# soften_collect, layer 0: building the one-hot tiles of the aggregation matmuls moves from the vector engine to the scalar engine

A Trainium2 kernel in raw Bass, reviewed for correctness before it was run.

## The reference

~~~python
import numpy as np
import jax
import jax.numpy as jnp
def _softmax(x, axis=-1):
    return jax.nn.softmax(x, axis=axis)
def _gelu(x):
    return jax.nn.gelu(x, approximate=True)
def _silu(x):
    return jax.nn.silu(x)
def _sigmoid(x):
    return jax.nn.sigmoid(x)
def _layernorm(x, axis=-1, eps=1e-05):
    m = jnp.mean(x, axis=axis, keepdims=True)
    v = jnp.var(x, axis=axis, keepdims=True)
    return (x - m) / jnp.sqrt(v + eps)
def _scatter_add(tgt, idx, src, axis=0):
    return tgt.at[idx].add(src)
def _segment_sum(src, seg, n):
    return jax.ops.segment_sum(src, seg, n)
kernel_name = 'mk_gnn_resnorm_d1_gnn_r8_e66906'
def setup_inputs(seed: int=0):
    np.random.seed(seed)
    _w = jnp.asarray
    def _rec_inputs():
        import jax
        import jax.numpy as jnp
        _gk = jax.random.key(seed)
        x = -6.415e-05 + 1 * jax.random.normal(jax.random.fold_in(_gk, 1), (2500, 512), jnp.float32)
        src = jax.random.randint(jax.random.fold_in(_gk, 2), (40000,), 0, 2500, jnp.int32)
        dst = jax.random.randint(jax.random.fold_in(_gk, 3), (40000,), 0, 2500, jnp.int32)
        _o = jnp.argsort(dst, stable=True)
        src = src[_o]
        dst = dst[_o]
        edge_type_10 = jax.random.randint(jax.random.fold_in(_gk, 12), (40000,), 0, 10, jnp.int32)
        edge_weight = 0.000747931 + 0.998196 * jax.random.normal(jax.random.fold_in(_gk, 13), (40000,), jnp.float32)
        return (x, src, dst, edge_type_10, edge_weight)
    x, src, dst, edge_type_10, edge_weight = _rec_inputs()
    def _L0_gnn_setup():
        import jax, jax.numpy as jnp
        import numpy as np
        N, E, H, D, C, L = (2500, 40000, 8, 64, 512, 2)
        def layer_norm(x, g, b, eps=1e-05):
            mu = x.mean(-1, keepdims=True)
            var = ((x - mu) ** 2).mean(-1, keepdims=True)
            return (x - mu) / jnp.sqrt(var + eps) * g + b
        key = jax.random.key(seed)
        ks = jax.random.split(key, 14)
        s = 0.02
        x = jax.random.normal(ks[0], (N, C), jnp.float32)
        edge_index = jax.random.randint(ks[1], (2, E), 0, N, jnp.int32)
        edge_type = jax.random.randint(ks[2], (E,), 0, 10, jnp.int32)
        edge_repre = jax.random.normal(ks[3], (E,), jnp.float32)
        Wq = jax.random.normal(ks[4], (L, C, C), jnp.float32) * s
        Wk = jax.random.normal(ks[5], (L, C, C), jnp.float32) * s
        Wv = jax.random.normal(ks[6], (L, C, C), jnp.float32) * s
        Ws = jax.random.normal(ks[7], (L, C, C), jnp.float32) * s
        bq = jnp.zeros((L, C), jnp.float32)
        bk = jnp.zeros((L, C), jnp.float32)
        bv = jnp.zeros((L, C), jnp.float32)
        bs = jnp.zeros((L, C), jnp.float32)
        W1 = jax.random.normal(ks[8], (C, 2 * C), jnp.float32) * s
        b1 = jnp.zeros((2 * C,), jnp.float32)
        W2 = jax.random.normal(ks[9], (2 * C, C), jnp.float32) * s
        b2 = jnp.zeros((C,), jnp.float32)
        ln_g = jnp.ones((C,), jnp.float32)
        ln_b = jnp.zeros((C,), jnp.float32)
        return {'x': x, 'edge_index': edge_index, 'edge_type': edge_type, 'edge_repre': edge_repre, 'Wq': Wq, 'bq': bq, 'Wk': Wk, 'bk': bk, 'Wv': Wv, 'bv': bv, 'Ws': Ws, 'bs': bs, 'W1': W1, 'b1': b1, 'W2': W2, 'b2': b2, 'ln_g': ln_g, 'ln_b': ln_b}
    _L0_gnn_all = _L0_gnn_setup()
    _L0_gnn_in = {k: v for k, v in _L0_gnn_all.items() if k in ('Wq', 'bq', 'Wk', 'bk', 'Wv', 'bv', 'Ws', 'bs', 'W1', 'b1', 'W2', 'b2', 'ln_g', 'ln_b')}
    del _L0_gnn_all
    return {'x': x, 'src': src, 'dst': dst, 'edge_type_10': edge_type_10, 'edge_weight': edge_weight, 'L0_gnn_Wq': _L0_gnn_in['Wq'], 'L0_gnn_bq': _L0_gnn_in['bq'], 'L0_gnn_Wk': _L0_gnn_in['Wk'], 'L0_gnn_bk': _L0_gnn_in['bk'], 'L0_gnn_Wv': _L0_gnn_in['Wv'], 'L0_gnn_bv': _L0_gnn_in['bv'], 'L0_gnn_Ws': _L0_gnn_in['Ws'], 'L0_gnn_bs': _L0_gnn_in['bs'], 'L0_gnn_W1': _L0_gnn_in['W1'], 'L0_gnn_b1': _L0_gnn_in['b1'], 'L0_gnn_W2': _L0_gnn_in['W2'], 'L0_gnn_b2': _L0_gnn_in['b2'], 'L0_gnn_ln_g': _L0_gnn_in['ln_g'], 'L0_gnn_ln_b': _L0_gnn_in['ln_b']}
def reference(x, src, dst, edge_type_10, edge_weight, L0_gnn_Wq, L0_gnn_bq, L0_gnn_Wk, L0_gnn_bk, L0_gnn_Wv, L0_gnn_bv, L0_gnn_Ws, L0_gnn_bs, L0_gnn_W1, L0_gnn_b1, L0_gnn_W2, L0_gnn_b2, L0_gnn_ln_g, L0_gnn_ln_b):
    import jax
    import jax.numpy as jnp
    def _L0_gnn_ref(x, edge_index, edge_type, edge_repre, Wq, bq, Wk, bk, Wv, bv, Ws, bs, W1, b1, W2, b2, ln_g, ln_b):
        import jax, jax.numpy as jnp
        import numpy as np
        N, E, H, D, C, L = (2500, 40000, 8, 64, 512, 2)
        def layer_norm(x, g, b, eps=1e-05):
            mu = x.mean(-1, keepdims=True)
            var = ((x - mu) ** 2).mean(-1, keepdims=True)
            return (x - mu) / jnp.sqrt(var + eps) * g + b
        src, dst = (edge_index[0], edge_index[1])
        enc = x
        scale = 1.0 / jnp.sqrt(jnp.float32(D))
        for l in range(L):
            q = (x @ Wq[l] + bq[l]).reshape(N, H, D)
            k = (x @ Wk[l] + bk[l]).reshape(N, H, D)
            v = (x @ Wv[l] + bv[l]).reshape(N, H, D)
            a = (q[dst] * k[src]).sum(-1) * scale
            amax = jax.ops.segment_max(a, dst, num_segments=N)
            amax = jnp.where(jnp.isfinite(amax), amax, 0.0)
            e = jnp.exp(a - amax[dst])
            denom = jax.ops.segment_sum(e, dst, num_segments=N)
            alpha = e / (denom[dst] + 1e-16)
            agg = jax.ops.segment_sum(alpha[:, :, None] * v[src], dst, num_segments=N).reshape(N, C)
            x = agg + (x @ Ws[l] + bs[l]) + enc
        x = layer_norm(x, ln_g, ln_b)
        x = jax.nn.relu(x @ W1 + b1) @ W2 + b2 + x
        x = layer_norm(x, ln_g, ln_b)
        return x + enc
    edge_index = jnp.stack([src, dst])
    x = _layernorm(x + _L0_gnn_ref(x, edge_index, edge_type_10, edge_weight, L0_gnn_Wq, L0_gnn_bq, L0_gnn_Wk, L0_gnn_bk, L0_gnn_Wv, L0_gnn_bv, L0_gnn_Ws, L0_gnn_bs, L0_gnn_W1, L0_gnn_b1, L0_gnn_W2, L0_gnn_b2, L0_gnn_ln_g, L0_gnn_ln_b), axis=-1)
    return x
_drawn_inputs = setup_inputs
def setup_inputs(seed=0):
    import zlib
    import numpy as np
    out = dict(_drawn_inputs(seed))
    spreads = {'L0_gnn_bq': (0.0, 0.8),
     'L0_gnn_bk': (0.0, 0.8),
     'L0_gnn_bv': (0.0, 0.1),
     'L0_gnn_bs': (0.0, 0.1),
     'L0_gnn_b1': (0.0, 0.542),
     'L0_gnn_b2': (0.0, 0.1),
     'L0_gnn_ln_g': (1.0, 0.2),
     'L0_gnn_ln_b': (0.0, 0.1)}
    factors = {'L0_gnn_Wq': 5.039, 'L0_gnn_Wk': 4.929}
    for name, (base, spread) in spreads.items():
        noise = np.random.default_rng([zlib.crc32(name.encode()), seed]).standard_normal(out[name].shape)
        drawn = base * np.exp(spread * noise) if base else spread * noise
        out[name] = jnp.asarray(drawn.astype(out[name].dtype))
    for name, factor in factors.items():
        out[name] = (out[name] * factor).astype(out[name].dtype)
    return out
~~~

## The kernel before

This version passed the check below.

Parts that the change does not touch are left out, as marked.

~~~python
import concourse.bass as bass
from concourse import mybir
from contextlib import ExitStack
F32 = mybir.dt.float32
F32R = mybir.dt.float32r
U8 = mybir.dt.uint8
BF16 = mybir.dt.bfloat16
I32 = mybir.dt.int32
ALU = mybir.AluOpType
ACT = mybir.ActivationFunctionType
AX = mybir.AxisListType
P = 128
NODES, EDGES, C, HEADS, LAYERS = 2500, 40000, 512, 8, 2
HID = 2 * C
D = C // HEADS
KC = C // P
FC = HID // P
BLOCKS = -(-NODES // P)
ROWS = BLOCKS * P
TPS = 2
SE = TPS * P
EDGE_ROWS = -(-EDGES // SE)
FINE_ROWS = -(-EDGES // P)
FINE = FINE_ROWS + BLOCKS - 1
FINE_GROUPS = -(-FINE // P)
FINE_TABLE = FINE_GROUPS * P
SCORE_STEPS = -(-FINE // TPS)
STEPS = SCORE_STEPS
TILES = STEPS * TPS
CHUNKS = P // HEADS
CT = -(-FINE // CHUNKS)
SCORED = CT * CHUNKS
SLOTS = CT * P
HALF = 8
TAIL = SCORE_STEPS % HALF
BODY = 2 * HALF
USES = BODY + 1
HALVES = -(-STEPS // HALF)
LISTED = HALVES * HALF
MIXED = -(-STEPS // BODY)
LONE = BLOCKS + BLOCKS % 2
RING, V_RING = HALF, BODY
EARLY = HALF
assert EARLY * TPS * C == 2 * 2 * KC * C
PRODS = 2
EVS = 4
HOT_STEPS, HOTS = 2, 4
PAIR = HOT_STEPS * SE
AGG = C + HEADS
XS = 4
LOCALS = 4
BIASES = 4
KEY_BIAS = slice(96, 98)
NONE = 255
OUTS = 3
SIDE = 3 * KC + 1
PER_STEP = -(-OUTS * SIDE // HALF)
BIG = 1e30
PAD_DST = 1 << 20
EPS = 1e-5
assert TILES == FINE and LISTED * TPS <= SCORED and LONE // TPS <= STEPS // BODY
assert SCORED <= FINE_TABLE and SCORED == -(-SCORE_STEPS // HALF) * HALF * TPS
Q_BY = 5
# ... lines 64 to 66 left out
class Phase:
    def __init__(self, nc, stack, tag):
        self.nc, self.stack, self.tag, self.sems = nc, stack, tag, []
    def sb(self, name, shape, dt=F32):
        return self.stack.enter_context(self.nc.sbuf_tensor(f"{self.tag}_{name}", shape, dt))
    def ps(self, name, shape):
        return self.stack.enter_context(self.nc.psum_tensor(f"{self.tag}_{name}", shape, F32))
    def sem(self, name):
        self.sems.append(self.nc.alloc_semaphore(f"{self.tag}_{name}"))
# ... lines 76 to 79 left out
def chain(eng, sem):
    count = [0]
    def link(ins):
        count[0] += 1
        ins.then_inc(sem, 1)
        eng.wait_ge(sem, count[0])
    return link
# ... lines 87 to 118 left out
def first_keys(nc, k):
    with ExitStack() as stack:
        ph = Phase(nc, stack, "keys0")
        KS = 4
# ... lines 123 to 149 left out
        WHAT, OWNERS = (4, 3), (2 * BLOCKS, BLOCKS)
# ... lines 151 to 176 left out
        QUART = 512 // P
        QUARTS = -(-CT // QUART)
# ... lines 179 to 200 left out
        TABLES_AT, KEYS_AT, ENDS_AT, STEPS_AT = 8, 12, 15, 16
# ... lines 202 to 209 left out
        MIXED_GROUP = P // TPS // BODY
# ... lines 211 to 214 left out
        with nc.Block() as block:
# ... lines 216 to 287 left out
            def _(pe):
# ... lines 289 to 346 left out
                for b in range(1, BLOCKS):
# ... lines 348 to 353 left out
                    if b == 1:
                        pe.wait_ge(counted, 1)
                        nc.tensor.matmul(small[:, 0:BLOCKS + 1], k.ones[:], count[:], start=True, stop=True).then_inc(summed, 1)
                    if b == TABLES_AT:
                        turn_tables()
# ... lines 359 to 426 left out
            def _(dve):
# ... lines 428 to 452 left out
                SHIFT = P.bit_length() - 1
                def sizes():
                    dve.wait_ge(summed, 1)
                    link(v.tensor_copy(start[:], small[:, 0:BLOCKS + 1]))
                    v.tensor_copy(start_i[:], start[:])
# ... lines 458 to 683 left out
        ph.give_back()
def side_product(nc, out, xt, w, bias, ones, c, n):
    if c == KC:
        return nc.tensor.matmul(out, ones, bias, start=False, stop=True)
    a, b = ((0, 0), (0, 1), (1, 0))[n]
    return nc.tensor.matmul(out, xt[:, a, c, :], w[b][:, c, :], start=c == 0 and n == 0, stop=False)
def gather_rows(nc, k, pool, table, rows, sources, index, held, first_index, wait_index, asked, arrived, rows_used, used, steps, begun=0):
# ... lines 691 to 695 left out
    pool.wait_ge(first_index, 1)
    def gather_half(half, turn, times, n_steps=HALF):
        wait_index(half, turn, times)
        for s in range(n_steps):
# ... lines 700 to 702 left out
            for t in range(TPS):
                at = bass.IndirectOffsetOnAxis(ap=index[:, turn, s * TPS + t:s * TPS + t + 1], axis=0)
                nc.gpsimd.indirect_dma_start(rows[:, slot, t, :], None, table, at).then_inc(arrived[slot], 16)
    for turn in range(begun, turns if begun else 0):
        gather_half(turn, turn, 0)
# ... lines 708 to 714 left out
def score(nc, k, layer):
    with ExitStack() as stack:
# ... lines 717 to 725 left out
        if later:
            with ExitStack() as early:
                early.enter_context(nc.sbuf_tensor("score_pad", [P, BLOCKS * 2 * C - 2 * KC * C], F32))
                w_raw = early.enter_context(nc.sbuf_tensor("score_w_raw", [P, 2, KC, C], F32))
# ... lines 730 to 752 left out
        FULL = (BLOCKS - 1) // 2
        PAIRS = HALF // HOT_STEPS
        assert FULL * 2 + 1 == BLOCKS - 1 and SCORE_STEPS == BLOCKS * HALF + TAIL and TAIL % HOT_STEPS == 0 and 2 < TAIL < HALF
        with nc.Block() as block:
# ... lines 757 to 768 left out
            def _(sp):
                def load_local(pair, slot):
                    sp.dma_start(local[:, slot, :], k.local_d[bass.ds(sp.snap(pair * PAIR), PAIR)].partition_broadcast(P)
                                 ).then_inc(local_in[slot], 16)
                def first_node(place):
                    return sp.snap(sp.value_load(k.order_row[0:1, bass.ds(place, 1)], min_val=0, max_val=BLOCKS - 1) * P)
# ... lines 775 to 777 left out
                def load_base(node):
                    sp.dma_start(skip[:], k.x[bass.ds(node, P), :]).then_inc(base_in, 16)
                def store_skip(half, place):
                    node = first_node(place)
                    sp.wait_ge(skip_done, half + 1)
                    sp.dma_start(k.skip_d[layer][bass.ds(node, P), :], skip[:]).then_inc(skip_stored, 16)
                def locals_of(half, slots):
                    for i in slots:
                        sp.wait_ge(hot_ready, PAIRS * half + i + 1)
                        load_local(PAIRS * half + i + LOCALS, i)
                def run_half(half, q, skip_before, place, next_place, now_base):
# ... lines 789 to 801 left out
                    if place is not None:
                        node = first_node(place)
                        sp.wait_ge(v_done, half + 2)
                        sp.dma_start(k.v_d[bass.ds(node, P), :], v_out[:]).then_inc(v_stored, 16)
                def load_matrix(i):
                    sp.dma_start(w_raw[:, i], matrices[i][layer].rearrange("(c p) n -> p c n", p=P)).then_inc(w_raw_in[i], 16)
# ... lines 808 to 824 left out
                sp.wait_ge(v_done, 2)
                sp.dma_start(k.v_d[bass.ds(node, P), :], v_out[:]).then_inc(v_stored, 16)
                run_half(1, 1, 1, 2, 3, True)
                with sp.Fori(1, FULL) as it:
# ... lines 829 to 838 left out
            def _(pe):
                pe.sem_inc(q_ready, RING)
                def product(item, u, half):
# ... lines 842 to 855 left out
                    if i == SIDE - 1:
                        ins.then_inc(done, 1)
                def body(it, sides):
                    for h in range(len(sides)):
# ... lines 860 to 862 left out
                        for s in range(HALF if len(sides) == 2 else TAIL):
# ... lines 864 to 866 left out
                            if s % HOT_STEPS == 0:
                                pe.wait_ge(hot_ready, PAIRS * half + s // HOT_STEPS + 1)
                            if s == Q_BY and sides[h] == "all":
                                pe.wait_ge(q_split, half + 2)
# ... lines 871 to 894 left out
            def _(dve):
# ... lines 896 to 922 left out
                def weight_low(i):
                    dve.wait_ge(w_hi, i + 1)
                    nc.vector.tensor_tensor(split_at[i][1][:], w_raw[:, i], split_at[i][0][:].bitcast(F32), ALU.subtract
                                            ).then_inc(w_lo, 1)
                def body(it, sides, weights=False):
                    for h in range(len(sides)):
                        half = 2 * it + h
# ... lines 930 to 957 left out
            def _(act):
# ... lines 959 to 961 left out
                def take_v(half):
                    act.wait_ge(v_product, half + 1)
                    act.wait_ge(v_stored, 16 * (half + 1))
                    nc.scalar.activation(v_out[:], new_v[:], ACT.Copy).then_inc(v_done, 1)
                def one_hot(pair, part, slot, times):
                    act.wait_ge(local_in[part], 16 * times)
                    nc.scalar.activation(hot[:, slot, :], local[:, part, :], ACT.Square, bias=k.iota_col[:, 0:1], scale=-1.0
                                         ).then_inc(squared, 1)
                    act.wait_ge(squared, pair + 1)
                    nc.scalar.activation(hot[:, slot, :], hot[:, slot, :].bitcast(F32), ACT.Relu, bias=k.ones[:, 0:1], scale=-1.0
                                         ).then_inc(hot_ready, 1)
                def weight_high(i):
                    act.wait_ge(w_raw_in[i], 16)
# ... lines 975 to 980 left out
                else:
                    act.wait_ge(k.marks_out, 16 * 3)
                def body(it, sides, weights=False):
                    ends = len(sides) == 1
                    for s in range(TAIL if ends else BODY):
# ... lines 986 to 1004 left out
def soften_collect(nc, k, layer):
    more = layer + 1 < LAYERS
    with ExitStack() as stack:
        ph = Phase(nc, stack, f"coll{layer}")
# ... lines 1009 to 1014 left out
        TURNS = 2 * V_RING // HALF
        index = ph.sb("index", [P, TURNS, HALF * TPS], I32)
        with ExitStack() as early:
            others = [early.enter_context(nc.sbuf_tensor(f"coll{layer}_others{i}", [P, SLOTS], BF16)) for i in range(2)]
        hot = ph.sb("hot", [P, HOTS, HOT_STEPS * TPS, P])
        ev = ph.sb("ev", [P, EVS, TPS, AGG])
        e_now = ph.sb("e_now", [P, 2, HALF * TPS, HEADS])
        assert HOTS * HOT_STEPS * TPS * P + EVS * TPS * AGG + 2 * HALF * TPS * HEADS >= 2 * SLOTS
        local_now = ph.sb("local_now", [P, TILES])
        order_up = ph.sb("order_up", [1, BLOCKS], I32)
        inv = ph.sb("inv", [P, HEADS])
        minus_ident = ph.sb("minus_ident", [P, P])
        with ExitStack() as early:
            fresh, fwd, bwd = (early.enter_context(nc.sbuf_tensor(f"coll{layer}_{n}", [P, w], dt))
                               for n, w, dt in (("fresh", SLOTS + 2, BF16), ("fwd", SLOTS, F32), ("bwd", SLOTS, F32)))
        if more:
            w_k = [ph.sb(f"w_k_{part}", [P, KC, C], F32R) for part in ("hi", "lo")]
            with ExitStack() as once:
                raw = once.enter_context(nc.sbuf_tensor("coll_raw", [P, 2, KC // 2, C], F32))
                rows_raw = once.enter_context(nc.sbuf_tensor("coll_rows_raw", [BIASES, C], F32))
                rows_hi, rows_lo = (once.enter_context(nc.sbuf_tensor(f"coll_rows_{part}", [BIASES, C], F32R)) for part in ("hi", "lo"))
# ... lines 1036 to 1041 left out
            bias_rows = (k.bq, k.bv, k.bs, k.bk)
        banks = ph.ps("banks", [P, 8, 512])
        flat_banks = banks[:].rearrange("p b n -> p (b n)")
        big, small, cols = flat_banks[:, 0:6 * 512], banks[:, 6, 0:2 * P], banks[:, 6, 2 * P:2 * P + 2]
        n_sums = 2 if more else 3
        sums = [banks[:, 2 * i:2 * i + 2, 0:AGG // 2] for i in range(n_sums)]
        sum_slots = [u % n_sums for u in range(USES)]
        def uses_since(u):
            return next(d for d in range(1, USES + 1) if sum_slots[(u - d) % USES] == sum_slots[u])
        def uses_before(half):
            return USES * (half // 2) + half % 2 * (HALF + 1)
        out_ps, xt_ps = [banks[:, 4, :], banks[:, 5, :]], banks[:, 6, :]
        e_ps = banks[:, 7, 0:2 * HALF * TPS * HEADS].rearrange("p (u t h) -> p u t h", u=2, h=HEADS)
        iota_ps = banks[:, 7, 512 - P:512]
        sorted_out, turned, minus_known = ph.sem("sorted_out"), ph.sem("turned"), ph.sem("minus_known")
        PIECES = (range(0, 8), range(8, CT))
        ends_ready, ends_turned = ph.sem("ends_ready"), ph.sem("ends_turned")
        carry_ready, carry_turned = ph.sem("carry_ready"), ph.sem("carry_turned")
        first_met, max_known, others_in = ph.sem("first_met"), ph.sem("max_known"), ph.sem("others_in")
        less_max, raised, back, steps = ph.sem("less_max"), ph.sem("raised"), ph.sem("back"), ph.sem("steps")
        e_known, cleared, fresh_in = ph.sem("e_known"), ph.sem("cleared"), ph.sem("fresh_in")
        gathered_before = [layer * -(-(STEPS - r) // V_RING) for r in range(V_RING)]
        first_index = ph.sem("first_index")
        index_in = [ph.sem(f"index_in{i}") for i in range(TURNS)]
        asked = ph.sem("asked")
        tables_up = ph.sem("tables_up")
        hot_ready, ev_dve, ev_act = ph.sem("hot_ready"), ph.sem("ev_dve"), ph.sem("ev_act")
        summed, added = ph.sem("summed"), ph.sem("added")
        e_taken, e_placed = ph.sem("e_taken"), ph.sem("e_placed")
        if more:
            raw_in = [ph.sem("raw_in0"), ph.sem("raw_in1")]
            w_hi, w_lo = ph.sem("w_hi"), ph.sem("w_lo")
            rows_in, rows_high, rows_split, rows_put = (ph.sem(n) for n in ("rows_in", "rows_high", "rows_split", "rows_put"))
            skip_in, x_steps, x_ready, x_turned = (ph.sem(n) for n in ("skip_in", "x_steps", "x_ready", "x_turned"))
            hi_ready, lo_ready, product, k_taken = (ph.sem(n) for n in ("hi_ready", "lo_ready", "product", "k_taken"))
            xt_stored, k_stored = ([ph.sem(f"{n}{u}") for u in range(2)] for n in ("xt_stored", "k_stored"))
        LOOPS = STEPS // BODY
        LAST_STEPS = STEPS % BODY
        READY = 2
        assert HALVES == 2 * LOOPS + 1 == BLOCKS - 1 + READY and LAST_STEPS < HALF and LAST_STEPS % HOT_STEPS == 0
        def steps_by(j, lone):
            pure = (j + 1) * (TILES - lone) // (BLOCKS * TPS)
            return pure + next(n for n in range(lone // TPS + 1) if n == lone // TPS or BODY * n - n >= pure)
        assert all(steps_by(j, lone) <= HALF * (j + READY) for j in range(BLOCKS - 1) for lone in range(0, LONE + 1, TPS))
        assert all(BODY * (j // 2) < HALF * (j + READY) for j in range(BLOCKS))
        scores = k.edge[:, 1:SCORED + 1, :].rearrange("p (c g) h -> p g c h", g=CT)
        flat = lambda x: x[:].rearrange("p h c -> p (h c)")
        flip = lambda x: x[:, ::-1]
        QUART = 4
        QUARTS = -(-CT // QUART)
        back_bank = lambda n: big[:, n % 4 * 512:(n % 4 + 1) * 512]
        def wait_from(eng, sem, count):
            if not isinstance(count, int) or count > 0:
                eng.wait_ge(sem, count)
        def node_block(eng, j):
            return eng.value_load(order_up[0:1, bass.ds(j, 1)], min_val=0, max_val=BLOCKS - 1)
        with nc.Block() as block:
            @block.gpsimd
            def _(pool):
                gather_rows(nc, k, pool, k.v_d, rows, k.step_src[:], index, TURNS - 1, first_index,
                            lambda half, turn, times: pool.wait_ge(index_in[turn], 16 * (times + 1)), asked, k.v_in, ev_dve,
                            lambda half, turn, times, s: 2 * USES * times + uses_before(turn) + s + 2 - turn % 2, STEPS, 1)
            @block.sync
            def _(sp):
# ... lines 1106 to 1110 left out
                def load(half, turn):
                    sp.dma_start(index[:, turn, :], k.step_src[:, bass.ds(half * n, n)]).then_inc(index_in[turn], 16)
                def load_when_free(half, turn, times=None):
                    count = USES + uses_before(turn - (TURNS - 1))
                    sp.wait_ge(ev_dve, count if times is None else 2 * USES * times + count)
                    load(half, turn % TURNS)
                def load_raw(m, i):
# ... lines 1118 to 1121 left out
                def load_skip(j):
                    node = first_node(j)
                    wait_from(sp, x_ready, j)
                    sp.dma_start(skip[:], k.skip_d[layer][bass.ds(node, P), :]).then_inc(skip_in, 16)
                def store_xt(j, u):
                    node = first_node(j)
                    sp.wait_ge(lo_ready, j + 2)
                    sp.dma_start(k.xt_d[bass.ds(node, P), :], xt[:, u].rearrange("p a c n -> p (a c n)").bitcast(F32)
                                 ).then_inc(xt_stored[u], 16)
                def store_k(j, u):
                    node = first_node(j)
                    sp.wait_ge(k_taken, j + 1)
                    sp.dma_start(k.k_d[bass.ds(node, P), :], k_out[:, u, :]).then_inc(k_stored[u], 16)
                def blocks_in(half, turn, times=None):
                    if times is not None:
                        load_when_free(half + (TURNS - 1), turn + TURNS - 1, times)
                    elif half + TURNS - 1 < HALVES:
                        load_when_free(half + TURNS - 1, half + TURNS - 1)
                    store_xt(half - (READY + 1), (turn + READY + 1) % 2)
                    if times is not None or half >= READY + 2:
                        store_k(half - (READY + 2), (turn + READY) % 2)
                    load_skip(half - (READY - 1))
# ... lines 1144 to 1153 left out
                else:
# ... lines 1155 to 1163 left out
                    for i in range(BIASES):
                        for part, at in ((rows_hi, 32 * i), (rows_lo, 32 * i + 1)):
                            sp.dma_start(k.bias[at:at + 1, :].bitcast(F32), part[i:i + 1, :].bitcast(F32)).then_inc(rows_put, 16)
                    load_when_free(4, 4)
                    sp.wait_ge(rows_put, 16 * 2 * BIASES)
# ... lines 1169 to 1186 left out
            def _(pe):
# ... lines 1188 to 1221 left out
                def key_product(j, u, items):
                    for i in items:
# ... lines 1224 to 1228 left out
                        if i == SIDE - 1:
                            last.then_inc(product, 1)
                def body(it, turns, products, n_steps=BODY):
                    for s in range(n_steps):
                        h = s // HALF
                        if s % HOT_STEPS == 0:
                            pe.wait_ge(hot_ready, BODY // HOT_STEPS * it + s // HOT_STEPS + 1)
                        step = pe.snap(USES * it + (s + 2 + USES))
                        pe.wait_ge(ev_dve, step)
                        pe.wait_ge(ev_act, step)
                        for t in range(TPS):
                            u = t if s == 0 else s + 1
                            if s == 0 or t == 0:
                                if s > 0 and uses_since(u) == n_sums:
                                    pe.wait_ge(added, step)
                                else:
                                    pe.wait_ge(added, USES * it + (u + 1 + USES + n_sums - uses_since(u)))
                            m = hot[:, s // HOT_STEPS % HOTS, (s % HOT_STEPS) * TPS + t, :]
                            for part in range(2):
# ... lines 1248 to 1250 left out
                            if s == 0 or t == TPS - 1:
                                last.then_inc(summed, 1)
                        if products[h]:
                            each = 2 if n_steps == BODY else -(-SIDE // n_steps)
# ... lines 1255 to 1273 left out
            def _(dve):
# ... lines 1275 to 1293 left out
                v.tensor_copy(order_up[:], flip(k.order_row[:]))
                v.tensor_copy(local_now[:], k.local_t[:, 0:TILES]).then_inc(tables_up, 1)
                dve.wait_ge(tables_up, 1)
                dve.wait_ge(ends_turned, 1)
# ... lines 1298 to 1311 left out
                for n in range(QUARTS + 1):
# ... lines 1313 to 1316 left out
                    if 0 < n <= QUARTS:
                        at = quarters[n - 1]
                        dve.wait_ge(first_met, n)
                        v.scalar_tensor_tensor(bwd[:, at], others[1][:, at], carry_col[:, 1:2], bwd[:, at], ALU.add, ALU.max
                                               ).then_inc(max_known, 1)
                def one_hot(pair, slot):
                    n = HOT_STEPS * TPS
                    nc.vector.tensor_tensor(hot[:, slot], iota_ps.unsqueeze(1).to_broadcast([P, n, P]),
                                            local_now[:, bass.ds(pair * n, n)].unsqueeze(2).to_broadcast([P, n, P]),
                                            ALU.is_equal).then_inc(hot_ready, 1)
                def place_e(half, u):
                    dve.wait_ge(e_taken, half + 1)
                    nc.vector.tensor_copy(e_ps[:, u], e_now[:, u]).then_inc(e_placed, 1)
                def weigh(n, s, times, half):
# ... lines 1331 to 1333 left out
                    nc.vector.tensor_tensor(
                        ev[:, s % EVS, :, 0:C].rearrange("p t (h d) -> p t h d", d=D),
                        rows[:, s % V_RING].rearrange("p t (h d) -> p t h d", d=D),
                        e_ps[:, s // HALF, s % HALF * TPS:(s % HALF + 1) * TPS, :].unsqueeze(3).to_broadcast([P, TPS, HEADS, D]),
                        ALU.mult).then_inc(ev_dve, 2 if s == 0 else 1)
                def block_sums(node_block):
                    return k.work[:, bass.ds(node_block * AGG, AGG)]
                def add(it, u, own):
                    at = block_sums(own).rearrange("p (b n) -> p b n", b=2)
                    dve.wait_ge(summed, USES * it + (u + EVS + 1))
                    dve.wait_ge(added, USES * it + (u + USES + n_sums))
                    nc.vector.tensor_tensor(at, at, sums[sum_slots[u]], ALU.add).then_inc(added, 1)
                def weight_low(m, i):
# ... lines 1347 to 1367 left out
                def low_part(j, u):
                    dve.wait_ge(hi_ready, j + 1)
                    v.tensor_tensor(flat_xt(u, 1), xt_ps, flat_xt(u, 0).bitcast(F32), ALU.subtract).then_inc(lo_ready, 1)
                dve.sem_inc(summed, EVS)
                dve.sem_inc(added, USES + n_sums)
                if more:
                    dve.sem_inc(lo_ready, 1)
                link(v.tensor_copy(iota_ps, k.iota_row[:]))
                one_hot(0, 0)
                one_hot(1, 1)
                dve.wait_ge(cleared, 1)
                place_e(0, 0)
                weigh(0, 0, 1, 0)
                weigh(1, 1, 1, 0)
                for pair in range(2, HOTS - 1):
                    one_hot(pair, pair)
                def body(it, blocks, weights, n_steps=BODY):
                    last = n_steps < BODY
                    for s in range(n_steps):
                        n = BODY * it + s
                        h, at = s // HALF, s % HALF
                        if not (last and s >= n_steps - 2):
                            weigh(n + 2, (s + 2) % BODY, it + (s + 2) // V_RING + 1, 2 * it + (s + 2) // HALF)
                        if at == 0:
                            owners = eight_values(nc, mybir.EngineType.DVE, k.block_row, n, BLOCKS - 1)
                        if s == 0:
                            add(it, 0, owners[0])
                            add(it, 1, dve.value_load(k.mixed_block[0:1, bass.ds(it, 1)], min_val=0, max_val=BLOCKS - 1))
                        else:
                            add(it, s + 1, owners[at])
                        pair = s // HOT_STEPS
                        if s % HOT_STEPS == HOT_STEPS - 1 and not (last and pair + HOTS - 1 >= n_steps // HOT_STEPS):
                            one_hot(BODY // HOT_STEPS * it + pair + HOTS - 1, (pair + HOTS - 1) % HOTS)
                        if at == 5 and not last:
                            place_e(2 * it + h + 1, 1 - h)
                        if weights and at in (2, 4):
                            weight_low(h, at // 2 - 1)
                        if weights and s == 6:
                            rows_low()
                        if blocks[h]:
                            j = 2 * it + h - READY
                            if at == 1:
                                dve.wait_ge(added, USES * it + (uses_before(h) + USES + n_sums))
                                own = node_block(dve, j)
                                assemble(j, own, 0)
                            if at in (2, 3):
                                assemble(j, own, at - 1)
                            if at == 7 or s == n_steps - 1:
                                low_part(j, (h + READY) % 2)
                if not more:
                    with dve.Fori(0, LOOPS) as it:
                        body(it, (False, False), False)
                    body(LOOPS, (False,), False, LAST_STEPS)
                else:
                    body(0, (False, False), True)
                    body(1, (True, True), False)
                    with dve.Fori(2, LOOPS) as it:
                        body(it, (True, True), False)
                    body(LOOPS, (True,), False, LAST_STEPS)
                    j = BLOCKS - 1
                    dve.wait_ge(added, USES * LOOPS + LAST_STEPS + 1 + USES + n_sums)
                    own = node_block(dve, j)
                    for part in range(3):
# ... lines 1431 to 1433 left out
            def _(act):
                act.sem_inc(ev_act, USES)
                nc.scalar.activation(k.work[:], k.ones[:, 0:1].to_broadcast([P, BLOCKS * AGG]), ACT.Copy, scale=0.0
                                     ).then_inc(cleared, 1)
                for n in range(QUARTS + 1):
                    if n < QUARTS:
                        at = slice(n * QUART * P, min((n + 1) * QUART, CT) * P)
                        act.wait_ge(less_max, n + 1)
                        nc.scalar.activation(bwd[:, at], big[:, at], ACT.Exp, scale=float(D) ** -0.5).then_inc(raised, 1)
                    if n > 0:
                        g = (n - 1) * QUART
                        m = min(QUART, CT - g)
                        act.wait_ge(back, n)
                        nc.scalar.activation(scores[:, g:g + m],
                                             back_bank(n - 1)[:, 0:m * P].rearrange("p (g c h) -> p g c h", g=m, h=HEADS),
                                             ACT.Copy).then_inc(e_known, 1)
                def entries(half):
                    return eight_values(nc, mybir.EngineType.Activation, k.score_row, HALF * half, SCORED)
                def other_entry(body):
                    return act.value_load(k.mixed_score[0:1, bass.ds(body, 1)], min_val=0, max_val=SCORED)
                def take_e(u, i, entry):
                    ins = nc.scalar.copy(e_now[:, u, i * TPS:(i + 1) * TPS, :], k.edge[:, bass.ds(entry, TPS), :])
                    if i == HALF - 1:
                        ins.then_inc(e_taken, 1)
                def take_two(entry, other):
                    for i, at in enumerate((entry, other)):
                        nc.scalar.copy(e_now[:, 0, i:i + 1, :], k.edge[:, bass.ds(at, 1), :])
                def weight_high(m, i):
                    act.wait_ge(raw_in[i], 16 * (m + 1))
                    nc.scalar.activation(split_at[m][0][:, half_rows(i)], raw[:, i], ACT.Copy).then_inc(w_hi, 1)
                def rows_up():
                    act.wait_ge(rows_in, 16 * BIASES)
                    nc.scalar.activation(rows_hi[:], rows_raw[:], ACT.Copy).then_inc(rows_high, 1)
                def high_part(j, u, stored):
                    act.wait_ge(x_turned, j + 1)
                    wait_from(act, product, j - 1)
                    wait_from(act, xt_stored[u], stored)
                    nc.scalar.activation(flat_xt(u, 0), xt_ps, ACT.Copy).then_inc(hi_ready, 1)
                def take_k(j, u, stored):
                    act.wait_ge(product, j + 1)
                    wait_from(act, k_stored[u], stored)
                    nc.scalar.activation(k_out[:, u, :], out_ps[u], ACT.Copy).then_inc(k_taken, 1)
                def body(it, highs, takes, weights, n_steps=BODY):
                    last = n_steps < BODY
                    for s in range(n_steps):
                        h, at = s // HALF, s % HALF
                        half = 2 * it + h
                        if at == 0:
                            act.wait_ge(e_taken, half + 1)
                        act.wait_ge(summed, USES * it + (s + EVS - 2 if s >= EVS else s + EVS - 3))
                        nc.scalar.activation(ev[:, s % EVS, :, C:AGG], e_now[:, h, at * TPS:(at + 1) * TPS, :], ACT.Copy
                                             ).then_inc(ev_act, 2 if s == 0 else 1)
                        if at == 1 and not last:
                            wait_from(act, e_placed, half)
                            next_entries = entries(half + 1)
                        if 1 <= at <= 4 and not last:
                            for i in (2 * at - 2, 2 * at - 1):
                                if h == 1 and i == 0:
                                    take_two(next_entries[0], other_entry(it + 1))
                                else:
                                    take_e(1 - h, i, next_entries[i])
                        if weights and at in (1, 3):
                            weight_high(h, at // 2)
                        if weights and s == 5:
                            rows_up()
                        if highs[h] and at == 0:
                            high_part(half - (READY + 1), (h + READY + 1) % 2, 16 * (it - 2 + h))
                        if takes[h] and at == 2:
                            take_k(half - (READY + 2), (h + READY) % 2, 16 * (it - 2))
                act.wait_ge(e_known, QUARTS)
                first_entries = entries(0)
                take_two(first_entries[0], other_entry(0))
                for i in range(1, HALF):
                    take_e(0, i, first_entries[i])
                none = (False, False)
                if not more:
                    with act.Fori(0, LOOPS) as it:
                        body(it, none, none, False)
                    body(LOOPS, none, none, False, LAST_STEPS)
                else:
# ... lines 1514 to 1528 left out
def finish(nc, k):
    GB = 4
    GROUPS = BLOCKS // GB
    GN = GB * P
    ZS = 4
    with ExitStack() as stack:
# ... lines 1535 to 1552 left out
        PIECES = 4
        with ExitStack() as early:
            raw_t = early.enter_context(nc.sbuf_tensor("mlp_raw", [P, PIECES, KC, C], F32))
# ... lines 1556 to 1574 left out
        with nc.Block() as block:
# ... lines 1576 to 1646 left out
            def _(dve):
                v = nc.vector
                marks, roots = [0], [0]
                def mark(ins):
                    marks[0] += 1
                    ins.then_inc(steps, 1)
                    return marks[0]
                def after(m):
                    dve.wait_ge(steps, m)
                def inverse_root(scale):
                    roots[0] += 1
                    dve.wait_ge(std_known, roots[0])
# ... lines 1659 to 1778 left out
            def _(act):
                roots = [0]
                def root(scale, mean_var):
                    roots[0] += 1
                    act.wait_ge(var_known, roots[0])
                    nc.scalar.activation(scale[:, 0], mean_var[:, :, 1], ACT.Sqrt, bias=k.eps[:, 0:1]).then_inc(std_known, 1)
                def y_high(g, blocks):
                    for i in blocks:
# ... lines 1787 to 1789 left out
                def h_high(g, f):
                    n = FC * g + f
                    act.wait_ge(h_product, n + 1)
                    if n >= 2:
                        act.wait_ge(h_split, n - 1)
                    nc.scalar.activation(h_all[:, f % 2, :], h_ps[f % 2][:], ACT.Relu, bias=b1[:, f:f + 1]).then_inc(h_taken, 1)
                    nc.scalar.activation(h_hi[:, f, :], h_ps[f % 2][:], ACT.Relu, bias=b1[:, f:f + 1]).then_inc(h_taken, 1)
                def weight_high(i):
                    act.wait_ge(raw_in[i], 16)
# ... lines 1799 to 1881 left out
def graph_attention(nc, x, src, dst, Wq, bq, Wk, bk, Wv, bv, Ws, bs, W1, b1, W2, b2, ln_g, ln_b, out):
# ... lines 1883 to 1886 left out
    k.k_d, k.v_d = (nc.dram_tensor(n, [ROWS, C], F32).ap() for n in ("k_rows", "v_rows"))
    k.skip_d = [nc.dram_tensor(f"skip_rows{layer}", [ROWS, C], F32).ap() for layer in range(LAYERS)]
    k.others_d = [nc.dram_tensor(f"other_segments{i}", [P, SLOTS], BF16).ap() for i in range(2)]
    k.fresh_d = nc.dram_tensor("segment_starts", [P, SLOTS + 1], BF16).ap()
    k.xt_d = nc.dram_tensor("x_turned", [ROWS, 2 * C], F32).ap()
    k.local_d = nc.dram_tensor("local_dst", [FINE_TABLE * P], U8).ap()
    with ExitStack() as stack:
# ... lines 1894 to 1898 left out
        with ExitStack() as graph:
# ... lines 1900 to 1913 left out
            for layer in range(LAYERS):
                with ExitStack() as weights:
                    of_layer = Phase(nc, weights, f"layer{layer}")
                    with ExitStack() as early:
                        k.v_ring = early.enter_context(nc.sbuf_tensor(f"v_ring{layer}", [P, V_RING, TPS, C], F32))
# ... lines 1919 to 1925 left out
_WEIGHTS = ["Wq", "bq", "Wk", "bk", "Wv", "bv", "Ws", "bs", "W1", "b1", "W2", "b2", "ln_g", "ln_b"]
def kernel(**inputs):
# ... lines 1928 to 1940 left out
    args = {n: nc.dram_tensor(f"in_{n}", a.shape, mybir.dt.from_np(a.dtype), kind="ExternalInput").ap()
            for n, a in arrays.items()}
    out = nc.dram_tensor("out_0", (NODES, C), F32, kind="ExternalOutput").ap()
# ... lines 1944 to 1947 left out
~~~

## The change

In the layer that also computes the next layer's keys, the vector engine already carries the weighting, the block sums and the low parts. The change therefore moves the one-hot selection tiles to the scalar engine from pair 3 onward. Each tile is made as Relu(1 - (local - iota)^2): four Square activations with a per-partition bias taken from `local_now`, then one Relu over the whole slot. The vector engine still makes the first three pairs, and the last layer keeps the old path.

~~~diff
--- before.py
+++ after.py
@@ -1065,8 +1065,9 @@
         index_in = [ph.sem(f"index_in{i}") for i in range(TURNS)]
         asked = ph.sem("asked")
         tables_up = ph.sem("tables_up")
         hot_ready, ev_dve, ev_act = ph.sem("hot_ready"), ph.sem("ev_dve"), ph.sem("ev_act")
+        squared = ph.sem("squared")
         summed, added = ph.sem("summed"), ph.sem("added")
         e_taken, e_placed = ph.sem("e_taken"), ph.sem("e_placed")
         if more:
             raw_in = [ph.sem("raw_in0"), ph.sem("raw_in1")]
@@ -1395,9 +1396,9 @@
                             add(it, 1, dve.value_load(k.mixed_block[0:1, bass.ds(it, 1)], min_val=0, max_val=BLOCKS - 1))
                         else:
                             add(it, s + 1, owners[at])
                         pair = s // HOT_STEPS
-                        if s % HOT_STEPS == HOT_STEPS - 1 and not (last and pair + HOTS - 1 >= n_steps // HOT_STEPS):
+                        if not more and s % HOT_STEPS == HOT_STEPS - 1 and not (last and pair + HOTS - 1 >= n_steps // HOT_STEPS):
                             one_hot(BODY // HOT_STEPS * it + pair + HOTS - 1, (pair + HOTS - 1) % HOTS)
                         if at == 5 and not last:
                             place_e(2 * it + h + 1, 1 - h)
                         if weights and at in (2, 4):
@@ -1457,8 +1458,19 @@
                         ins.then_inc(e_taken, 1)
                 def take_two(entry, other):
                     for i, at in enumerate((entry, other)):
                         nc.scalar.copy(e_now[:, 0, i:i + 1, :], k.edge[:, bass.ds(at, 1), :])
+                def one_hot(pair, it, s):
+                    if s > 1:
+                        act.wait_ge(summed, USES * it + (s + EVS))
+                    else:
+                        act.wait_ge(summed, USES * it + EVS)
+                    slot, n = (s // HOT_STEPS + HOTS - 1) % HOTS, HOT_STEPS * TPS
+                    for i in range(n):
+                        ins = nc.scalar.activation(hot[:, slot, i, :], iota_ps, ACT.Square, bias=local_now[:, bass.ds(pair * n + i, 1)], scale=-1.0)
+                    ins.then_inc(squared, 1)
+                    act.wait_ge(squared, pair - (HOTS - 2))
+                    nc.scalar.activation(hot[:, slot], hot[:, slot], ACT.Relu, bias=k.ones[:, 0:1], scale=-1.0).then_inc(hot_ready, 1)
                 def weight_high(m, i):
                     act.wait_ge(raw_in[i], 16 * (m + 1))
                     nc.scalar.activation(split_at[m][0][:, half_rows(i)], raw[:, i], ACT.Copy).then_inc(w_hi, 1)
                 def rows_up():
@@ -1482,8 +1494,13 @@
                             act.wait_ge(e_taken, half + 1)
                         act.wait_ge(summed, USES * it + (s + EVS - 2 if s >= EVS else s + EVS - 3))
                         nc.scalar.activation(ev[:, s % EVS, :, C:AGG], e_now[:, h, at * TPS:(at + 1) * TPS, :], ACT.Copy
                                              ).then_inc(ev_act, 2 if s == 0 else 1)
+                        pair = s // HOT_STEPS
+                        if more and s % HOT_STEPS == HOT_STEPS - 1 and not (last and pair + HOTS - 1 >= n_steps // HOT_STEPS):
+                            if weights and s == 1:
+                                act.wait_ge(hot_ready, HOTS - 1)
+                            one_hot(BODY // HOT_STEPS * it + (pair + HOTS - 1), it, s)
                         if at == 1 and not last:
                             wait_from(act, e_placed, half)
                             next_entries = entries(half + 1)
                         if 1 <= at <= 4 and not last:
~~~

## The check

The check is the build for the chip, then a run in the instruction-level simulator with its race detector on. The run must end, and the outputs must be finite and agree with the reference within bounds. The ways it can end:

A. it passes
B. a data race: two accesses to the same memory (SBUF, PSUM or DRAM) that nothing orders, a PSUM bank conflict among them
C. a semaphore race: a wait that different increments can meet, or an increment or clear that is not ordered with a wait and can change what the wait sees
D. deadlock or hang: instructions wait on each other for ever, whether the build finds the cycle, the simulator stops, or the run times out
E. NaN or inf turns up in an output or on the way
F. wrong values: finite, but they differ from the reference by more than the check allows
G. a read of memory that was never written or still holds another tile's data, or an access out of bounds
H. the build refuses the kernel: no space, an operand or instruction that the hardware rules do not allow, or a check of the builder such as low-precision accumulation
I. the chip stops the program with an error

## The review, before the run

**Slots of `hot`.** At odd step s the scalar engine fills pair s//2+3 in slot (s//2+3)%4. That slot's previous pair served steps s-3 and s-2. PE raises `summed` twice at step 0 and once per later step, so after step s-2 it stands at 4+17·it+s. `act.wait_ge(summed, USES * it + (s + EVS))` asks for exactly that. For s=1 the old pair ended at step 15 of the body before, which gives 4+17·it; the other branch waits for that value. Safe.

**`hot_ready`.** The vector engine gives 3. The scalar engine waits `act.wait_ge(hot_ready, HOTS - 1)` before its first increment, so no PE wait can be met by the wrong engine. This assumes that only the first body passes `weights` as true, as the vector side shows. Bodies 0 to 9 give 8 each, and the last body of 6 steps gives none because pair+3 >= 3. The total is 83 pairs for 166 steps. The highest `local_now` column is 82·4+3 = 331, inside TILES = 332.

**`squared`.** There is one increment per pair, starting at pair 3, and the wait is pair-2, so it starts at 1. Only the last of four Squares increments; `take_e` relies on the same in-order completion.

**First use of memory.** Slot 3 of `hot` covers bytes 6144 to 8191, over the old `others[1]`. The vector engine reads that before its third `hot_ready`, so the same wait orders the overwrite. It also orders the writes of `local_now` and `iota_ps`.

**Deadlock.** A scalar step s needs PE step s-2, whose `ev_act` was raised earlier in scalar program order. `place_e` at step 5 needs `take_e` at scalar step 4, which follows only the one-hots of steps 1 and 3. The first `hot_ready` wait needs `place_e(0, 0)`, fed by the scalar prologue. No cycle was found.

**Numerics.** Differences are integers, so 1 - d² is 1 at equality and at most 0 elsewhere. A padding marker of 255 or 2^20 stays finite. `hot` is F32.

**Operands.** A bias with a loop-dependent offset, `local_now[:, bass.ds(pair * n + i, 1)]`, is new among the lines shown. Other dynamic slices are ordinary tensor operands. A builder refusal is possible but not indicated.

**PSUM bank 7.** This place deserves the least trust. `iota_ps = banks[:, 7, 512 - P:512]` occupies columns 384 to 511. `e_ps = banks[:, 7, 0:2 * HALF * TPS * HEADS]` occupies columns 0 to 255 of the same bank on the same partitions. Before the change only the vector engine used this bank in the loop: `weigh` and `one_hot` read it and `place_e` wrote it.

The scalar engine now reads it in `nc.scalar.activation(hot[:, slot, i, :], iota_ps, ACT.Square, ...)`. The vector engine still reads `e_ps` in `weigh` and writes it in `nc.vector.tensor_copy(e_ps[:, u], e_now[:, u])`.

The one-hot at scalar s=7 waits for PE step 5 (4+17·it+7). The vector engine's `add(it, 6)` waits for the same count, and `place_e` follows it directly. Both engines are released by one event, and four Squares run while the vector engine finishes the add and writes `e_ps`.

Neither later semaphore closes the gap. `e_taken` is raised at scalar step 4, before this read, so it does not cover it. On the scalar engine `e_placed` is waited for only at at==1, so next in the next half, after the read. `weigh` reads are not ordered against the Squares either.

The Trainium skill's PSUM page says that two engines on one bank and quadrant at once collide even at disjoint columns, reads against reads included, and that the guard must be by bank. The rest of the function keeps to that: sums in banks 0-3, products in 4 and 5, `xt_ps` in 6, each handed over by a semaphore. Only a detector that compares bytes alone would let this pass. Reading `k.iota_row` from SBUF would avoid it.

Chances: A 0.22, B 0.62, C 0.02, D 0.03, E 0.01, F 0.02, G 0.01, H 0.06, I 0.01.

Forecast: B

## The result

The version failed with a data race.

~~~text
PsumBankConflict: PSUM bank conflict (core 0): Activation READ(coll0_banks) and the earlier DVE READ(coll0_banks) both use PSUM bank 7, partitions 0-31, and nothing orders them: the earlier instruction is DVE instruction #643 and engine Activation is only synchronized with DVE instructions through #642. Two engines may not access one 2048-byte PSUM bank within the same 32-partition quadrant at the same time, reads included and whether or not their bytes overlap (here partitions 0-127 on DVE and 0-127 on Activation): the bank is one single-ported RAM per partition and the hardware does not arbitrate. On trn2 the NEFF runs to completion and NRT reports TRAINIUM_NC_ERROR_TYPE_PSUM_COLLISION (NRT_EXEC_COMPLETED_WITH_ERR, code 1004), a colliding read can return corrupted data and a colliding Activation or DVE write is mostly dropped; measured for every pairing of a PE write, an Activation read or write and a DVE read or write in one block, clean across quadrants and across banks. Order the two with a semaphore wait, or put them on different banks. (neuron-cc's scheduler fences such pairs, in a pass concourse does not run; Tile serializes the accesses to each PSUM bank.)
Prior Instruction I-6743 : DVE TensorTensor wait:S[graph_v_in2]>=32 out=[dt.float32@coll0_ev_set+2080:[[4160, 128], [520, 2], [1, 512]]] in=[dt.float32@v_ring0_set+2048:[[16384, 128], [1, 1024]], dt.float32@coll0_banks_set+3616:[[4096, 128], [1, 16], [0, 64]]] op=AluOpType.mult  update:S[coll0_ev_dve]++1
Current Instruction I-8006 : ACT Activation wait:S[coll0_summed]>=4 out=[dt.float32@coll0_hot_set+1536:[[2048, 128], [1, 128]]] in=[dt.float32@coll0_banks_set+3968:[[4096, 128], [1, 128]], dt.float32@coll0_local_now_set+12:[[332, 128], [1, 1]], -1, 0] func=ActivationFunctionType.Square 
~~~

## The repair

A later version passed the same check. Against the failing version:

~~~diff
--- before.py
+++ after.py
@@ -1460,19 +1460,19 @@
                     for i, at in enumerate((entry, other)):
                         nc.scalar.copy(e_now[:, 0, i:i + 1, :], k.edge[:, bass.ds(at, 1), :])
                 def one_hot(pair, it, s):
                     if s > 1:
                         act.wait_ge(summed, USES * it + (s + EVS))
                     else:
                         act.wait_ge(summed, USES * it + EVS)
                     slot, n = (s // HOT_STEPS + HOTS - 1) % HOTS, HOT_STEPS * TPS
                     for i in range(n):
-                        ins = nc.scalar.activation(hot[:, slot, i, :], iota_ps, ACT.Square, bias=local_now[:, bass.ds(pair * n + i, 1)], scale=-1.0)
+                        ins = nc.scalar.activation(hot[:, slot, i, :], k.iota_row[:], ACT.Square, bias=local_now[:, bass.ds(pair * n + i, 1)], scale=-1.0)
                     ins.then_inc(squared, 1)
                     act.wait_ge(squared, pair - (HOTS - 2))
                     nc.scalar.activation(hot[:, slot], hot[:, slot], ACT.Relu, bias=k.ones[:, 0:1], scale=-1.0).then_inc(hot_ready, 1)
                 def weight_high(m, i):
                     act.wait_ge(raw_in[i], 16 * (m + 1))
                     nc.scalar.activation(split_at[m][0][:, half_rows(i)], raw[:, i], ACT.Copy).then_inc(w_hi, 1)
                 def rows_up():
                     act.wait_ge(rows_in, 16 * BIASES)
                     nc.scalar.activation(rows_hi[:], rows_raw[:], ACT.Copy).then_inc(rows_high, 1)
~~~

## Why

**The fault.** `iota_ps = banks[:, 7, 512 - P:512]` and `e_ps = banks[:, 7, 0:2 * HALF * TPS * HEADS]` are views of one PSUM bank on the same 128 partitions. Before the change, no scalar-engine line shown touched bank 7 inside the step loop. There the vector engine read both views and wrote `e_ps`.

The change gave the scalar engine a read of this bank: `nc.scalar.activation(hot[:, slot, i, :], iota_ps, ACT.Square, ...)`. It added no wait that orders this read against every `weigh` and `place_e` of the vector engine; some earlier ones are ordered, the ones that run beside it are not.

**The vector instruction.**
- Bank 7 starts at element 7·512 = 3584. Offset 3616 is therefore element 32 of `e_ps`, which is half 0, step 2, at 16 elements per step.
- `v_ring0_set+2048` is ring slot 2 (1024 elements per slot), and `coll0_ev_set+2080` is `ev` slot 2 (1040 per slot).
- The wait for 32 on `v_in2` is two gathers of 16, so this is the first use of that slot.
- It is thus `weigh(2, 2, 1, 0)`, the first work of `body(0, ...)` at s=0.

**The scalar instruction.**
- `hot+1536` is slot 3 at 512 elements per slot. `local_now+12` is pair 3 with i=0. `summed>=4` is `USES * 0 + EVS`.
- It is thus the first Square of the first scalar one-hot, in body 0 at s=1.

**Why nothing orders them.**
- The value 4 on `summed` comes from `dve.sem_inc(summed, EVS)`, before any matmul step. That wait stands for no PE work, and so for no `weigh`.
- The other guard is `act.wait_ge(hot_ready, HOTS - 1)`. It reaches the vector engine's third `one_hot`, the last line before its body.
- The very next vector work is `weigh(2, ...)`. This fits "only synchronized with DVE instructions through #642", with the conflict at #643.

The views use columns 384 to 511 and 0 to 255 and both accesses are reads. The rule named in the message goes by bank and quadrant, "reads included and whether or not their bytes overlap".

**The repair.** One operand changes: `iota_ps` becomes `k.iota_row[:]`. The vector engine already fills `iota_ps` with `v.tensor_copy(iota_ps, k.iota_row[:])`, so the values are the same.

`banks` is [P, 8, 512] in F32, which is all 16 KiB of PSUM per partition. While it is held, `k.iota_row` must lie in SBUF; its allocation itself is left out. No scalar line shown touches bank 7 in the loop any more. The shared access is removed rather than hidden, so this is a cure.

The rest of the change is untouched by the repair and passed with it: the `squared` chain, the `summed` waits, the `hot_ready` hand-over, the `not more` gate, the loop-dependent bias and the Square/Relu form. None of it belongs to the fault.

**Not settled.** The tool stopped at the first pair. Whether later trips would also have been reported, for example a Square against the write in `place_e`, was not run. Neither was a repair that keeps `iota_ps` and adds semaphores.

## On a chip

Yes, it can do harm if the two accesses overlap in time. The Trainium skill's page "PSUM — Partial Sum Buffer" reports measurements on trn2 in which a ScalarE read beside a VectorE read of one bank and quadrant raised PSUM_COLLISION, even at disjoint columns, with colliding reads mostly returning wrong data and the run ending with status 1004. How often this kernel's accesses would overlap on a chip is not shown.

## The review in hindsight

The forecast was right in letter and cause. The deciding step was to place `iota_ps` and `e_ps` in bank 7 by their slices, and then to ask which semaphore separates the new scalar read from the vector engine's uses.

The worked example was not the pair the tool met first. The review reasoned about s=7 against `place_e` and gave the missing order against the real partner one sentence: "`weigh` reads are not ordered against the Squares either." For the pair that the tool reported, that sentence is correct.

The first conflict could have been found by the same reading. The review noted that `hot_ready` orders the Squares after the third vector `one_hot`, and that the s=1 branch waits for 4+17·it. With it=0, that 4 is the preset from `dve.sem_inc(summed, EVS)`, so the wait carries no matmul. The next vector work after that `one_hot` is `weigh(n + 2, ...)` at s=0, which reads `e_ps`.

The 0.22 left for a pass rested on a detector that might compare bytes alone. The tool checks banks.

## What to carry to other kernels

When work moves from one engine to another, list the PSUM bank of every operand that moves with it, inputs as well as outputs, and look for views of other data in the same bank. On trn2 two engines must be ordered by bank and quadrant; disjoint columns and read against read do not excuse them. A wait that is met by a preset count orders nothing later than that preset. If the constant also lies in SBUF, the second engine can read it there and stay off the shared bank; the write of that copy must still be ordered before the read.
